# A change to a kernel

A Trainium2 kernel in raw Bass. Each change is traced through the code before it is run; then its result is given, and at the end why.

## The inputs

From the reference program:

~~~python
kernel_name = 'mk_prb_d1_jaxref_r8_12c2d6'
~~~

The reference program's inputs, by name, type and shape:

~~~text
L0_attn_hidden_states: float32 [4, 512, 512]
L0_attn_Wq: float32 [4096, 512]
L0_attn_Wk: float32 [1024, 512]
L0_attn_Wv: float32 [1024, 512]
L0_attn_Wo: float32 [512, 4096]
L0_attn_Wg: float32 [4096, 512]
L0_attn_Win: float32 [32, 512]
L0_attn_dt_bias: float32 [32]
L0_attn_A_log_bias: float32 [32]
L0_attn_gnorm_w: float32 [128]
L0_ffn_router_w: float32 [512, 16]
L0_ffn_router_b: float32 [16]
L0_ffn_router_bias: float32 [16]
L0_ffn_ew1: float32 [16, 512, 128]
L0_ffn_eb1: float32 [16, 128]
L0_ffn_ew2: float32 [16, 512, 128]
L0_ffn_eb2: float32 [16, 128]
L0_ffn_ew3: float32 [16, 128, 512]
L0_ffn_eb3: float32 [16, 512]
L0_ffn_sw1: float32 [512, 256]
L0_ffn_sb1: float32 [256]
L0_ffn_sw2: float32 [512, 256]
L0_ffn_sb2: float32 [256]
L0_ffn_sw3: float32 [256, 512]
L0_ffn_sb3: float32 [512]
~~~

## The kernel

This version passes the check below. Parts that the changes do not touch are left out, as marked.

~~~python
from contextlib import ExitStack
import numpy as np
import concourse.bass as bass
from concourse import mybir
F32 = mybir.dt.float32
F32R = mybir.dt.float32r
I32 = mybir.dt.int32
ALU = mybir.AluOpType
ACT = mybir.ActivationFunctionType
AX = mybir.AxisListType
P = 128
HID = 512
KC = HID // P
H, KV, D = 32, 8, 128
HG = H // KV
# ... lines 16 to 18 left out
ROWS = B // HALVES
NT = ROWS * NCH
NTA = HALVES * NT
TOK = NT * P
E, GROUPS = 16, 4
EG = E // GROUPS
PICKS = 2
MT = NTA * PICKS + E
RMS_EPS = 1e-5
LN_EPS = 1e-5
MASKED = -1e30
LW = H + E
STEPS = KV * ROWS
HALF_PIECES = 6 + 14 * KV + 4
# ... lines 33 to 39 stand in the diff
          gdram, xnd, xts, coefd, rld, bdram, slotmap, part, osd, out):
    ctx = ExitStack()
    with ctx:
        place = {}
        def sb(name, shape, dt=F32):
            t = ctx.enter_context(nc.sbuf_tensor(name, shape, dt))
            place[name] = (nc.sbuf_base - 4 * int(np.prod(shape[1:])), shape)
            return t
        def as_f32(name):
            offset, shape = place[name]
            return nc.alloc_sbuf_tensor_at(name + "_f32", shape, F32, offset=offset)
        def pb(name):
            return ctx.enter_context(nc.psum_tensor(name, [P, 512], F32))
        gate = sb("gate", [P, HG, 512])
        yb = sb("yb", [P, NCH, 512])
        xnh = sb("xnh", [P, KC, TOK], F32R)
        xnl = sb("xnl", [P, KC, TOK], F32R)
        wqh = sb("wqh", [P, KC, 512], F32R)
        wql = sb("wql", [P, KC, 512], F32R)
        experts = nc.alloc_sbuf_tensor_at("experts", [P, E, 1024], F32, offset=place["gate"][0])
        acc = sb("acc", [P, NT, HID])
        coef = sb("coef", [P, 4, NT, H])
        negG = coef[:, 0]
        dt = coef[:, 1]
        wdec = coef[:, 2]
        cdec = coef[:, 3]
# ... lines 66 to 75 stand in the diff
        woh = sb("woh", [P, HG, 512], F32R)
        wol = sb("wol", [P, HG, 512], F32R)
        wkvh = sb("wkvh", [P, KC, 256], F32R)
        wkvl = sb("wkvl", [P, KC, 256], F32R)
        stage = sb("stage", [P, 2, 512])
        qh = sb("qh", [P, HG, 512], F32R)
        ql = sb("ql", [P, HG, 512], F32R)
        kh = sb("kh", [P, 512], F32R)
        kl = sb("kl", [P, 512], F32R)
        knh = sb("knh", [P, 3, P], F32R)
        knl = sb("knl", [P, 3, P], F32R)
        vh = sb("vh", [P, 512], F32R)
        vl = sb("vl", [P, 512], F32R)
        vf = sb("vf", [P, 512])
# ... lines 90 to 127 left out
        khf, klf, vhf, vlf, zhf, qhf, qlf, wghf, wglf = [
            as_f32(name) for name in ("kh", "kl", "vh", "vl", "zh", "qh", "ql", "wgh", "wgl")]
        gflat, rflat, yflat, gmflat = flat(gate), flat(rs), flat(yb), flat(gm)
# ... lines 131 to 147 left out
        def xtile(t):
            if t < NT:
                return acc[:, t, :]
            return gate[:, t - NT, :] if t < NT + 4 else yb[:, t - NT - 4, :]
# ... lines 152 to 159 left out
        m12 = gflat[:, 768:1280].rearrange("p (k t n) -> p k t n", k=PICKS, t=NTA)
# ... lines 161 to 166 left out
        qflat, lflat = flat(qhf), flat(qlf)
# ... lines 168 to 173 left out
        rr, bb, ee_ = [qflat[:, 1344 + i * 32:1376 + i * 32].rearrange("p (k t) -> p k t", k=PICKS)
                       for i in range(3)]
        ri = qflat[:, 1440:1472].bitcast(I32)
        rq = qflat[:, 1472:1504]
        prod = y2[:].rearrange("p (k t n) -> p k t n", k=PICKS, t=NTA)
        cmp_t = lflat[0:1, 0:(MT - E) * (E - 1)].rearrange("p (i e) -> p i e", i=MT - E)
        ef = lflat[0:1, 768:768 + MT - E]
# ... lines 181 to 185 left out
        w12h = [flat(qh)[:, j * 1024:(j + 1) * 1024] for j in range(2)]
        w12l = [flat(ql)[:, j * 1024:(j + 1) * 1024] for j in range(2)]
        w3h = [woh[:, j, :] for j in range(2)]
        w3l = [wol[:, j, :] for j in range(2)]
        xraw = [y2[:], st[:], vf[:], cosb[:]]
        mxh = [wkvh[:, 2 * j:2 * j + 2, :].rearrange("p a b -> p (a b)").rearrange("p (k n) -> p k n", k=KC)
               for j in range(2)]
        mxl = [wkvl[:, 2 * j:2 * j + 2, :].rearrange("p a b -> p (a b)").rearrange("p (k n) -> p k n", k=KC)
               for j in range(2)]
        mth = [gmflat[:, j * P:(j + 1) * P] for j in range(2)]
        mgs = [gmflat[:, 256 + j * P:256 + (j + 1) * P] for j in range(2)]
        mht = [gmflat[:, 512 + j * P:512 + (j + 1) * P] for j in range(2)]
        mhh = [vwh[:, j * P:(j + 1) * P] for j in range(4)]
        mhl = [vwl[:, j * P:(j + 1) * P] for j in range(4)]
# ... lines 200 to 206 stand in the diff
        LG = [SC, YI]
        TZ = [(zh, zl), (wfh, wfl), (vwh, vwl), (sth, stl)]
        TOU = [OU, YE, YI, SC]
        UP = [(PJ[0], PJ[1]), (TR, CS)]
        DN = [[OU, YE, YI, SC], [YI, SC, YI, SC]]
        MX, MU, MH, MO = [PJ[0], PJ[1]], [TR, CS], SC, [OU, YE]
        def sem(name):
            return ctx.enter_context(nc.semaphore(name))
        per_step = dict(
            proj=10, tr=2, score=4, cstate=3, yinter=3, yintra=4, ssq=4, oproj=4,
            vraw=1, ropehi=5, vhi=1, knhi=1, dec=4, expg=3, vwhi=3, whi=4, sthi=3, tanh=4, ysq=4, ssqc=4,
            rsln=1, rms=1, zhi=4,
            coef=1, roperd=5, rope=5, q3lo=1, knlo=1, wsc=4, wlo=4, vwlo=3, stt=3, stlo=3, yt=3, y=4, gated=4, u=4, z=4, accd=4,
            ropelo=4, vlo=1, gmask=4, zlo=4,
        )
        LAGGED = {"oproj", "rsln", "rms", "zhi", "z", "accd", "zlo"}
        S = {k: sem("s_" + k) for k in per_step}
# ... lines 224 to 227 left out
        x_in = [sem(f"x_in{j}") for j in range(XQ)]
# ... lines 229 to 232 left out
        br_out = sem("br_out")
# ... lines 234 to 248 left out
        xts_out = [sem(f"xts_out{j}") for j in range(4)]
# ... lines 250 to 270 left out
        rsoft = sem("rsoft")
        rexp = sem("rexp")
        rk_made = sem("rk_made")
        rk_done = sem("rk_done")
        rk_read = sem("rk_read")
        slots_made = sem("slots_made")
        sc_copied = sem("sc_copied")
        sc_out = sem("sc_out")
        idx_in = sem("idx_in")
        u_up = sem("u_up")
        u_act = sem("u_act")
        u_silu = sem("u_silu")
        u_mul = sem("u_mul")
        u_hi = sem("u_hi")
# ... lines 285 to 291 stand in the diff
        m12_hi = sem("m12_hi")
        m12_lo = sem("m12_lo")
        m3_hi = sem("m3_hi")
        m3_lo = sem("m3_lo")
        mx_tr = sem("mx_tr")
        mx_hi = sem("mx_hi")
        mx_lo = sem("mx_lo")
        m_up = sem("m_up")
        m_tanh = sem("m_tanh")
        m_gs = sem("m_gs")
        m_h = sem("m_h")
        m_ht = sem("m_ht")
        mh_hi = sem("mh_hi")
# ... lines 305 to 313 stand in the diff
        def value(name, s, half, k):
            n = per_step[name]
            if name in LAGGED:
                s = s + half
            return n * (s + 1) + k
        class At:
            def __init__(self, eng, s, half):
                self.eng, self.s, self.half = eng, s, half
            def wait(self, name, k):
                self.put(S[name], value(name, self.s, self.half, k))
            def before(self, name, k):
                self.put(S[name], value(name, self.s, self.half, k - per_step[name]))
            def put(self, semaphore, count):
                if self.eng is nc.sync:
                    hold(self.eng, semaphore, count)
# ... lines 329 to 332 left out
        def hold(eng, semaphore, count):
            eng.wait_ge(semaphore, count)
            eng.sem_inc(passed, 1)
        def end_phase(eng):
            eng.drain().then_inc(phase, 1)
            hold(eng, phase, 4)
# ... lines 339 to 349 left out
        def _(sp):
            for name, n in per_step.items():
                sp.sem_inc(S[name], n)
            sp.sem_inc(wsplit_lo, 2)
            sp.sem_inc(m12_lo, 2)
            sp.sem_inc(m3_lo, 2)
            sp.sem_inc(m_dn, 4)
            def piece(half, n, src):
                hold(sp, wsplit_lo, piece_base(half) + n[0] + 1)
                sp.dma_start(stage[:, n[1], 0:src.shape[-1]], src).then_inc(stg[n[1]], 16)
            xv = x.rearrange("h t p n -> p (h t) n")
            for j in range(XQ):
                if j < 4:
                    sp.dma_start(acc[:, 2 * j:2 * j + 2, :], xv[:, 2 * j:2 * j + 2, :]).then_inc(x_in[j], 16)
                else:
                    sp.dma_start((gate, yb)[j - 4][:], xv[:, 4 * j - 8:4 * j - 4, :]).then_inc(x_in[j], 16)
                if j == 0:
# ... lines 367 to 373 stand in the diff
                if t > NT:
                    hold(sp, xt_lo, t)
                    for k in range(2):
                        hi_lo = (qh, ql)[k]
                        sp.dma_start(xts[k, :, t - 1 - NT, :], plain(hi_lo[:, (t - 1) % 4, :])).then_inc(
                            xts_out[(t - 1) % 4], 16)
                if t < NTA:
                    hold(sp, xt_made, t + 1)
                    sp.dma_start(xnd[t], xring[t % 4]).then_inc(xn_out[t % 4], 16)
            hold(sp, br_lo, 1)
            sp.dma_start(bdram[:, 0, :], plain(brh)).then_inc(br_out, 16)
            sp.dma_start(bdram[:, 1, :], plain(brl)).then_inc(br_out, 16)
            for j in range(4):
                piece(0, (2 + j, j % 2), wq[0, j])
            hold(sp, gt_copied, 1)
            for t in range(NTA):
                sp.dma_start(gdram[t // NT, :, t % NT, :], gT[t % 4 * H:(t % 4 + 1) * H, t // 4, :]).then_inc(g_out, 16)
            hold(sp, rl_made, 1)
            sp.dma_start(rld, rlog.rearrange("p t n -> p (t n)")).then_inc(cf_out, 16)
            hold(sp, cf_made, 1)
            sp.dma_start(coefd, cfall[:, :, NT:NTA, :]).then_inc(cf_out, 16)
            for j in range(4):
                hold(sp, xn_out[j], 16 * 4)
            def attention(half):
                with sp.Fori(0, KV) as kv:
                    kvn = (kv + 1) % KV
                    for b in range(ROWS):
                        s = half * STEPS + kv * ROWS + b
                        at = At(sp, s, half)
                        def gload(c):
# ... lines 404 to 411 left out
                            src = gdram[bass.ds(half, 1), bass.ds(kv * HG, HG), b * NCH + c, :]
# ... lines 413 to 415 left out
                        def att_piece(j, src):
                            piece(half, (6 + kv * 14 + j, j % 2), src)
                        def row(w, k, j):
                            return w[bass.ds(k, 1), j].rearrange("o p n -> (o p) n")
                        if b == 0:
                            att_piece(0, row(wg, kv, 0))
                            att_piece(1, row(wg, kv, 1))
                            hold(sp, g_out, 16 * NTA)
                            hold(sp, phase, 4)
                            gload(0)
                            gload(1)
                            att_piece(2, row(wg, kv, 2))
                            att_piece(3, row(wg, kv, 3))
                            gload(2)
                            att_piece(4, row(wo, kv, 0))
                            att_piece(5, row(wo, kv, 1))
                            gload(3)
                        else:
                            gload(0)
                            gload(1)
                            att_piece(6, row(wo, kv, 2))
                            att_piece(7, row(wo, kv, 3))
# ... lines 438 to 441 left out
                            att_piece(10, row(wq, kv + 1, 0))
                            att_piece(11, row(wq, kv + 1, 1))
                            att_piece(12, row(wq, kv + 1, 2))
                            att_piece(13, row(wq, kv + 1, 3))
# ... lines 446 to 448 left out
            def shared_bias(half):
                hold(sp, br_out, 48)
# ... lines 451 to 457 left out
            hold(sp, cf_out, 32)
            hold(sp, u_up, u_count(0, 0))
            sp.dma_start(rlg.rearrange("p t n -> p (t n)"), rld).then_inc(rt_in, 16)
            sp.dma_start(rtb, rtab.partition_broadcast(P)).then_inc(rt_in, 16)
            for blk in range(2):
                hold(sp, u_up, u_count(0, 2 * blk + 1))
                for j in range(4):
                    hold(sp, xts_out[j], 16 * 4)
                for k in range(2):
                    src = xts[k, :, blk * NCH:(blk + 1) * NCH, :].rearrange("p t (k n) -> p k t n", k=KC)
                    for kc in range(KC):
                        dst = plain((xnh, xnl)[k][:, kc, blk * L:(blk + 1) * L])
                        sp.dma_start(dst.rearrange("p (t n) -> p t n", t=NCH), src[:, kc]).then_inc(xn_in[blk], 16)
                if blk == 0:
                    shared_bias(0)
            for j in range(4):
                piece(1, (2 + j, j % 2), wq[0, j])
            hold(sp, u_add, 8)
            sp.dma_start(part.rearrange("t p n -> p t n"), acc[:]).then_inc(part_out, 16)
            hold(sp, part_out, 16)
            sp.dma_start(acc[:], xv[:, NT:NTA, :]).then_inc(x1_in, 16)
            attention(1)
# ... lines 480 to 486 stand in the diff
                hold(sp, m3_lo, k + 1)
                sp.dma_start(raw3[par], row[:, 1024:1536]).then_inc(m3_in[par], 16)
            def load_bias(bias, k, four):
                hold(sp, m_dn, k + 1)
                sp.dma_start(plain(mb12[four]), bias[:, 0:256]).then_inc(mb_in[four], 16)
                sp.dma_start(plain(mb3[four]), bias[:, 256:768]).then_inc(mb_in[four], 16)
            at.before("u", 4)
            load_up(0)
            load_up(1)
            at.before("expg", 3)
            at.before("gmask", 4)
            for e in range(2):
                load_down(wm[e], e, e)
# ... lines 500 to 505 left out
            hold(sp, u_up, u_count(1, 3))
            for e in range(2, E):
                load_down(wm[e], e, e % 2)
                load_bias(bdram[e], e, e % 4)
                if e + 2 < E:
                    if e + 2 == E - 4:
                        hold(sp, u_down, 2 * NT)
                    load_up(e + 2)
            hold(sp, slots_made, 1)
            with sp.Fori(E // 4, MT // 4) as q:
                for j in range(4):
                    k = q * 4 + j
                    e = sp.value_load(etab[0:1, bass.ds(k, 1)], min_val=0, max_val=E - 1)
                    load_down(wm[bass.ds(e, 1), :, :].rearrange("o p n -> (o p) n"), k, j % 2)
# ... lines 520 to 525 stand in the diff
            for t in range(NT):
                hold(sp, cb, NT + t + 1)
                sp.dma_start(out[1, t], acc[:, t, :]).then_inc(out_done, 16)
            sp.wait_ge(out_done, 16 * NTA)
        @block.gpsimd
        def _(pool):
            g = nc.gpsimd
            made = [0]
            def link(ins):
                made[0] += 1
# ... lines 536 to 545 stand in the diff
                                 pattern=[[-1, P]], channel_multiplier=1))
            link(g.affine_select(out=upper[:], in_=upper[:], compare_op=ALU.is_ge, fill=0.0, base=0,
                                 pattern=[[1, P]], channel_multiplier=-1))
            link(g.affine_select(out=amask[:], in_=amask[:], compare_op=ALU.is_ge, fill=MASKED, base=0,
                                 pattern=[[1, P]], channel_multiplier=-1))
            assert made[0] <= CONSTS
            pool.sem_inc(const_made, CONSTS - made[0])
            def split_lo(half, n, hi_out, lo_out):
                pool.wait_ge(wsplit_hi, piece_base(half) + n[0] + 1)
                g.tensor_tensor(lo_out, stage[:, n[1], 0:lo_out.shape[-1]], hi_out.bitcast(F32), ALU.subtract).then_inc(wsplit_lo, 1)
            for t in range(NTA):
                if t % NT == 0:
                    pool.wait_ge(ln_rstd, t // NT + 1)
                if t >= 4:
                    pool.wait_ge(xn_out[t % 4], 16 * (t // 4))
                    pool.wait_ge(xt_tr, t - 3)
                g.tensor_scalar(xring[t % 4], xtile(t), mv[:, t, 0:1], rstd[:, t:t + 1], ALU.subtract,
                                ALU.mult).then_inc(xt_made, 1)
# ... lines 564 to 570 left out
            pool.wait_ge(br_out, 48)
# ... lines 572 to 577 left out
            def attention(half):
                with pool.Fori(0, KV) as kv:
                    for b in range(ROWS):
                        s = half * STEPS + kv * ROWS + b
                        at = At(pool, s, half)
                        def w_lo(j, hi_out, lo_out):
                            split_lo(half, (6 + kv * 14 + j, j % 2), hi_out, lo_out)
# ... lines 585 to 616 left out
                                weight_lo(2)
                            elif j == 2:
                                gmasked(1)
                        for c in range(NCH - 1):
                            z_lo(pool, at, c + 1)
                            if c < 2:
                                gmasked(c + 2)
                            if b == 1:
                                for j in (2 * c, 2 * c + 1):
                                    if j < 2:
                                        w_lo(8 + j, wkvflat(wkvh, j), wkvflat(wkvl, j))
                                    else:
                                        w_lo(8 + j, wqh[:, j - 2, :], wql[:, j - 2, :])
                            elif half == 1 and c == 2:
# ... lines 631 to 642 stand in the diff
                for i in range(4):
                    o = slice(i * PW, (i + 1) * PW)
                    split_lo(half, (n0 + i, i % 2), wgfh[:, o], wgfl[:, o])
                for c in range(NCH):
                    z_lo(pool, at, c, *TZ[c])
                at.wait("zlo", 4)
            def h_lo(half, f):
                pool.wait_ge(u_hi, u_count(half, f))
                g.tensor_tensor(HL[f], gm[:, f % 2, :], HH[f].bitcast(F32), ALU.subtract).then_inc(u_lo, 1)
            attention(0)
            flush(0)
            h_lo(0, 0)
            g.memset(yb[:], 0.0).then_inc(cleared, 1)
            h_lo(0, 1)
            g.memset(rs[:], 1.0).then_inc(cleared, 1)
            h_lo(0, 2)
            h_lo(0, 3)
            for j in range(4):
                split_lo(1, (2 + j, j % 2), wqh[:, j, :], wql[:, j, :])
            pool.wait_ge(slots_made, 1)
            attention(1)
            flush(1)
            def gather_x(k):
# ... lines 666 to 672 stand in the diff
            for k in range(4):
# ... lines 674 to 695 stand in the diff
            def split_hi(half, n, hi_out):
                act.wait_ge(stg[n[1]], ((piece_base(half) + n[0] - n[1]) // 2 + 1) * 16)
                a.activation(hi_out, stage[:, n[1], 0:hi_out.shape[-1]], ACT.Copy).then_inc(wsplit_hi, 1)
            for dst, src in ((cosb[:], cos), (sinb[:], sin), (dtbb[:], dtb.partition_broadcast(P)),
                             (nA[:], alog.partition_broadcast(P)), (rbb[:], rb.partition_broadcast(P)),
                             (rbiasb[:], rbias.partition_broadcast(P)), (gn[:], gnw), (b1t[:], b1), (b2t[:], b2),
                             (orderb[:], order.partition_broadcast(P))):
                act.dma_start(dst, src).then_inc(const_in, 16)
            act.wait_ge(const_in, 16 * CONST_DMAS)
            act.wait_ge(const_made, CONSTS)
            a.activation(onesr[:], ones[:], ACT.Copy)
            a.activation(gn[:], gn[:], ACT.Copy, scale=0.5).then_inc(aseq, 1)
            a.activation(b1t[:], b1t[:], ACT.Copy, scale=0.5).then_inc(aseq, 1)
            a.activation(nA[:], nA[:], ACT.Exp).then_inc(aseq, 1)
# ... lines 710 to 712 left out
            for r in range(HALVES):
# ... lines 714 to 716 left out
                for t in range(r * NT, (r + 1) * NT):
                    act.wait_ge(xt_tr, t + 1)
                    if t >= NT + 4:
                        act.wait_ge(xts_out[t % 4], 32)
# ... lines 721 to 735 left out
            for j in range(4):
                act.wait_ge(xts_out[j], 64)
# ... lines 738 to 750 left out
            def attention(half):
                with act.Fori(0, KV) as kv:
                    for b in range(ROWS):
                        s = half * STEPS + kv * ROWS + b
                        at = At(act, s, half)
                        def w_hi(j, hi_out):
                            split_hi(half, (6 + kv * 14 + j, j % 2), hi_out)
# ... lines 758 to 785 left out
                        def silu_gate(c):
# ... lines 787 to 789 left out
                            a.activation(gate[:, c, :], PJ[c % 2][:], ACT.Tanh, scale=0.5).then_inc(S["tanh"], 1)
# ... lines 791 to 869 left out
            act.wait_ge(rsoft, 1)
            a.activation(sm, sm, ACT.Exp).then_inc(rexp, 1)
            h_hi(0, 1)
            for f in (2, 3):
                h_act(0, f)
                h_hi(0, f)
            act.wait_ge(u_down, NT)
            for j in range(4):
                split_hi(1, (2 + j, j % 2), wqh[:, j, :])
            act.wait_ge(cleared, 2)
            attention(1)
            flush(1)
            later = {}
            def load_number(k):
# ... lines 884 to 890 stand in the diff
                act.wait_ge(m12_lo, k + 1)
                a.activation(w12h[k % 2], raw, ACT.Copy).then_inc(m12_hi, 1)
            def w3_hi(k):
                act.wait_ge(m3_in[k % 2], 16 * (k // 2 + 1))
                a.activation(w3h[k % 2], raw3[k % 2], ACT.Copy).then_inc(m3_hi, 1)
            def x_hi(k):
                act.wait_ge(mx_tr, k + 1)
                a.activation(mxh[k % 2], MX[k % 2][:].rearrange("p (k n) -> p k n", k=KC), ACT.Copy).then_inc(mx_hi, 1)
# ... lines 899 to 909 stand in the diff
            h_hi(1, 1)
            w12_hi(0)
            h_act(1, 2)
            h_hi(1, 2)
            w12_hi(1)
            h_act(1, 3)
            h_hi(1, 3)
            x_hi(0)
            x_hi(1)
            At(act, 2 * STEPS, 1).wait("oproj", 4)
            w3_hi(0)
            act.wait_ge(u_lo, u_count(1, 3))
            act.wait_ge(slots_made, 1)
            for i in range(MT):
                if E <= i + 3 < MT:
                    load_number(i + 3)
                act.wait_ge(m_up, i + 1)
                if i >= 2:
                    act.wait_ge(m_gs, i - 1)
                a.activation(mth[i % 2], MU[i % 2][:, 0:P], ACT.Tanh, scale=0.5).then_inc(m_tanh, 1)
                if i + 2 < MT:
                    x_hi(i + 2)
                act.wait_ge(m_ht, i + 1)
                a.activation(mhh[i % 4], MH[:, 0:P], ACT.Copy, scale=0.5).then_inc(mh_hi, 1)
                if i + 2 < MT:
                    w12_hi(i + 2)
                if i:
# ... lines 937 to 946 stand in the diff
                nc.tensor.matmul(out_, a_hi, b_hi, start=first, stop=False)
                nc.tensor.matmul(out_, a_hi, b_lo, start=False, stop=False)
                return nc.tensor.matmul(out_, a_lo, b_hi, start=False, stop=last)
            pe.wait_ge(const_made, CONSTS)
            pe.wait_ge(const_in, 16 * CONST_DMAS)
            def turn_rows(t):
                pe.wait_ge(xt_made, t + 1)
                if t >= 2:
                    pe.wait_ge(xt_lo, t - 1)
                for k in range(KC):
                    ins = nc.tensor.transpose(PJ[t % 2][:, k * P:(k + 1) * P], xring[t % 4][:, k * P:(k + 1) * P],
                                              ident[:])
                ins.then_inc(xt_tr, 1)
# ... lines 960 to 992 left out
            def attention(half):
                with pe.Fori(0, KV) as kv:
                    for b in range(ROWS):
                        s = half * STEPS + kv * ROWS + b
# ... lines 997 to 1000 left out
                        def weights(n):
                            pe.wait_ge(wsplit_lo, piece_base(half) + kv * 14 + 6 + n + 2)
# ... lines 1003 to 1173 left out
            def turn_x(k):
                pe.wait_ge(mx_in[k % 4], 16 * (k // 4 + 1))
# ... lines 1176 to 1181 left out
            def expert_up(i):
                pe.wait_ge(mx_lo, i + 1)
                pe.wait_ge(m12_lo, i + 1 + 2)
                pe.wait_ge(mb_in[i % 4], 32 * (i // 4 + 1))
# ... lines 1186 to 1192 left out
                nc.tensor.matmul(bank, onesr[0:2, :], mb12[i % 4], start=False, stop=True).then_inc(m_up, 1)
# ... lines 1194 to 1198 left out
            def expert_down(i):
                pe.wait_ge(mh_lo, i + 1)
                pe.wait_ge(m3_lo, i + 1 + 2)
                if i >= 2:
                    pe.wait_ge(m_ev, i - 1)
# ... lines 1204 to 1218 left out
            for i in range(MT):
                expert_up(i)
                if i + 2 < MT:
# ... lines 1222 to 1225 left out
            expert_down(MT - 1)
        @block.vector
        def _(dve):
            v = nc.vector
            n = [0]
            dve.wait_ge(const_made, CONSTS)
            dve.wait_ge(const_in, 16 * CONST_DMAS)
            def link(ins):
                n[0] += 1
                ins.then_inc(dseq, 1)
                dve.wait_ge(dseq, n[0])
            def bc(ap, shape, axis):
                return ap.unsqueeze(axis).broadcast_to(shape)
            def stats(t):
                dve.wait_ge(x_in[t // 2 if t < NT else t // 4 + 2], 16)
# ... lines 1241 to 1248 left out
            def low_parts(t):
                dve.wait_ge(xt_hi, t + 1)
                if t >= NT + 4:
                    dve.wait_ge(xts_out[t % 4], 32)
# ... lines 1253 to 1277 left out
            link(v.tensor_scalar(dd, zz, -1.0, None, ALU.mult))
# ... lines 1279 to 1293 left out
            link(v.tensor_tensor(ll, ll, ee, ALU.mult))
            link(v.tensor_tensor(ll, ll, dd, ALU.mult))
            link(v.scalar_tensor_tensor(cf[1], zz, 0.0, ll, ALU.max, ALU.add))
            link(v.tensor_scalar(gg, cf[1], -1.0, None, ALU.mult))
            v.tensor_tensor(gg, gg, bc(nA[:], [P, NTA, H], 1), ALU.mult).then_inc(g_made, 1)
# ... lines 1299 to 1302 left out
            v.tensor_scalar(cf[0], gc3, -1.0, None, ALU.mult).then_inc(gcum_made, 1)
# ... lines 1304 to 1308 left out
            link(v.tensor_tensor(cf[2], cf[2], cf[1], ALU.mult))
# ... lines 1310 to 1312 left out
            def late_z(at, c):
                at.wait("rms", 1)
                at.before("u", c + 1)
                v.scalar_tensor_tensor(yb[:, c, :], yb[:, c, :], gn[:, 0:1], rs[:, c, :], ALU.mult,
                                       ALU.mult).then_inc(S["z"], 1)
# ... lines 1318 to 1321 left out
            def attention(half):
                with dve.Fori(0, KV) as kv:
                    for b in range(ROWS):
                        s = half * STEPS + kv * ROWS + b
# ... lines 1326 to 1328 left out
                        def rope(i, bank):
# ... lines 1330 to 1344 left out
                            v.tensor_tensor(t1[:], PJ[bank][:], cosb[:], ALU.mult)
                            v.tensor_tensor(t2[0:hd, slot, :], PJ[bank][hd:D, :], sinb[0:hd, :], ALU.mult)
                            v.tensor_tensor(t2[hd:D, slot, :], PJ[bank][0:hd, :], sinb[hd:D, :],
                                            ALU.mult).then_inc(S["roperd"], 1)
                            at.wait("roperd", i + 1)
                            v.tensor_tensor(t2[:, slot, :], t1[:], t2[:, slot, :], ALU.add).then_inc(S["rope"], 1)
                        def weigh(c):
                            at.wait("score", c + 1)
                            at.wait("dec", c + 1)
                            for h in range(HG):
                                hs = slice(h * P, (h + 1) * P)
                                ins = v.scalar_tensor_tensor(gm[:, c % 2, hs], SC[:, hs], head(1, c, h),
                                                             gm[:, c % 2, hs], ALU.mult, ALU.mult)
                            ins.then_inc(S["wsc"], 1)
                        def vw_lo(c):
                            at.wait("vwhi", c + 1)
                            for h in range(HG):
                                hs = slice(h * P, (h + 1) * P)
                                ins = v.scalar_tensor_tensor(vwl[:, hs], vf[:, c * P:(c + 1) * P], head(2, c, h),
                                                             vwh[:, hs].bitcast(F32), ALU.mult, ALU.subtract)
                            ins.then_inc(S["vwlo"], 1)
                        v.tensor_copy(hcoef[:, b], coef[:, :, b * NCH:(b + 1) * NCH, bass.ds(kv * HG, HG)]).then_inc(
                            S["coef"], 1)
                        at.wait("coef", 1)
                        def gated(c):
                            at.wait("tanh", c + 1)
                            v.scalar_tensor_tensor(gate[:, c, :], gate[:, c, :], 1.0, PJ[c % 2][:], ALU.add,
                                                   ALU.mult).then_inc(S["gated"], 1)
# ... lines 1373 to 1391 left out
                        for c in range(NCH):
# ... lines 1393 to 1403 left out
                            if c < 3:
# ... lines 1405 to 1407 left out
                                else:
                                    at.wait("sthi", c)
                                    at.wait("stt", c)
                                    for h in range(HG):
                                        hs = slice(h * P, (h + 1) * P)
                                        ins = v.scalar_tensor_tensor(st[:, hs], st[:, hs], head(3, c, h),
                                                                     CS[:, hs], ALU.mult, ALU.add)
                                    ins.then_inc(S["stt"], 1)
                            if c:
                                at.wait("yinter", c)
                                at.wait("expg", c)
                                v.tensor_tensor(yb[:, c, :], YE[:], yb[:, c, :], ALU.mult).then_inc(S["yt"], 1)
# ... lines 1420 to 1433 left out
                        for c in range(NCH):
# ... lines 1435 to 1440 left out
                            v.tensor_tensor(yv, yv, gate[:, :, c * P:(c + 1) * P], ALU.mult).then_inc(S["u"], 1)
# ... lines 1442 to 1449 left out
            def h_mul(half, f):
                gv = gm[:, f % 2, :]
                dve.wait_ge(u_act, u_count(half, f))
                v.scalar_tensor_tensor(gv, gv, 1.0, t2[:, f % 2, :], ALU.add, ALU.mult).then_inc(u_silu, 1)
                dve.wait_ge(u_silu, u_count(half, f))
                v.scalar_tensor_tensor(gv, UP[f % 2][1][:], b2t[:, f % 2:f % 2 + 1], gv, ALU.add,
                                       ALU.mult).then_inc(u_mul, 1)
# ... lines 1457 to 1461 left out
            def best_two(first, second, vals, m, rest, work):
                shape = [P, NTA, m]
                left = vals
                for i, pick in enumerate((first, second)):
                    link(v.tensor_reduce(mx1[:, :, 0], left, AX.X, ALU.max))
                    link(v.tensor_tensor(work, left, mx1.broadcast_to(shape), ALU.is_equal))
                    link(v.tensor_tensor(work, work, bc(orderb[:, 0:m], shape, 1), ALU.mult))
                    link(v.tensor_reduce(mx1[:, :, 0], work, AX.X, ALU.max))
                    link(v.tensor_tensor(pick, work, mx1.broadcast_to(shape), ALU.is_equal))
                    if i == 0:
                        link(v.scalar_tensor_tensor(rest, pick, MASKED, vals, ALU.mult, ALU.add))
# ... lines 1473 to 1477 left out
            def route_groups():
# ... lines 1479 to 1481 left out
                link(v.tensor_tensor(sc_, sm, rcp1.broadcast_to([P, NTA, E]), ALU.mult))
# ... lines 1483 to 1487 left out
                link(v.tensor_scalar(keep, keep, -MASKED, MASKED, ALU.mult, ALU.add))
# ... lines 1489 to 1495 left out
            def over_picks(t):
                return t.unsqueeze(1).broadcast_to([P, PICKS, NTA, E])
            def route_slots():
# ... lines 1499 to 1514 left out
                link(v.tensor_tensor(cmp_e, ntl.unsqueeze(1).broadcast_to([P, E, E]),
                                     below.rearrange("p (e k) -> p e k", e=E), ALU.mult))
                summed(base_e, cmp_e)
                link(v.tensor_tensor(end_e, base_e, ntl, ALU.add))
                link(v.tensor_tensor(prod, m12, over_picks(pos), ALU.mult))
# ... lines 1520 to 1522 left out
                for table, result in ((base_e, bb), (numbers, ee_)):
                    for k in range(PICKS):
                        ins = v.tensor_tensor(prod[:, k], m12[:, k], table.unsqueeze(1).broadcast_to([P, NTA, E]),
                                              ALU.mult)
                    link(ins)
                    summed(result, prod)
                link(v.tensor_tensor(prod, m12, over_picks(sc_), ALU.mult))
                summed(gates[:].rearrange("p (t k) -> p k t", k=PICKS), prod)
# ... lines 1531 to 1536 left out
                link(v.scalar_tensor_tensor(bflat, rq, 1.0, bflat, ALU.min, ALU.mult))
                link(v.tensor_tensor(bflat, bflat, eflat, ALU.add))
                link(v.scalar_tensor_tensor(bflat, rflat2, float(MT), bflat, ALU.mult, ALU.add))
                link(v.scalar_tensor_tensor(bflat, rq, float(1 - P * MT), bflat, ALU.mult, ALU.add))
                link(v.tensor_copy(slots[:].rearrange("p (t k) -> p k t", k=PICKS), bb))
                link(v.tensor_tensor(cmp_t, tileno[0:1, 0:MT - E].unsqueeze(2).broadcast_to([1, MT - E, E - 1]),
                                     end_e[0:1, 0:E - 1].unsqueeze(1).broadcast_to([1, MT - E, E - 1]), ALU.is_ge))
                summed(ef, cmp_t)
                v.tensor_copy(etab[:, E:MT], ef).then_inc(slots_made, 1)
# ... lines 1546 to 1576 left out
            def w12_low(k):
                dve.wait_ge(m12_hi, k + 1)
                if k < E:
                    raw = experts[:, k, :]
                else:
                    raw = experts[:, bass.ds(later[k], 1), :].rearrange("p o n -> p (o n)")
                v.tensor_tensor(w12l[k % 2], raw, plain(w12h[k % 2]), ALU.subtract).then_inc(m12_lo, 1)
# ... lines 1584 to 1592 left out
            for i in range(MT):
                if E <= i + 3 < MT:
                    load_number(i + 3)
                dve.wait_ge(m_tanh, i + 1)
                v.scalar_tensor_tensor(mgs[i % 2], mth[i % 2], 1.0, MU[i % 2][:, 0:P], ALU.add, ALU.mult).then_inc(
# ... lines 1598 to 1601 left out
                v.tensor_tensor(mht[i % 2], mgs[i % 2], MU[i % 2][:, P:2 * P], ALU.mult).then_inc(m_h, 1)
                if i + 2 < MT:
                    x_low(i + 2)
                dve.wait_ge(mh_hi, i + 1)
                v.scalar_tensor_tensor(mhl[i % 4], MH[:, 0:P], 0.5, plain(mhh[i % 4]), ALU.mult,
                                       ALU.subtract).then_inc(mh_lo, 1)
                if i + 2 < MT:
                    w12_low(i + 2)
                if i + 1 < MT:
                    w3_low(i + 1)
            def add_picked(t):
                if t < NT:
                    tile = partb[t]
                    dve.wait_ge(part_in, 16 * NT)
# ... lines 1616 to 1627 stand in the diff
_OUT = (HALVES, NT, P, HID)
def kernel(**inputs):
    import concourse.bacc as bacc
    from concourse.bass_utils import run_bass_kernel_spmd
    a = {k: np.asarray(w) for k, w in inputs.items()}
    att = {k[8:]: w for k, w in a.items() if k.startswith("L0_attn_")}
    ffn = {k[7:]: w for k, w in a.items() if k.startswith("L0_ffn_")}
    def by_group(w, n):
        return w.reshape(KV, n, KC, P).transpose(0, 2, 3, 1)
    inv = (np.float32(1.0) / np.float32(10000.0) ** (np.arange(0, D, 2, dtype=np.float32) / np.float32(D)))
    ang = inv.astype(np.float32)[:, None] * np.arange(L, dtype=np.float32)[None, :]
    cos, sin = np.cos(ang).astype(np.float32), np.sin(ang).astype(np.float32)
    def up(ws):
        w = ws.reshape(HID, 2, P).transpose(1, 0, 2)
        return w.reshape(2, KC, P, P).transpose(0, 2, 1, 3).reshape(2, P, HID)
    shared = np.concatenate([up(ffn["sw1"]), up(ffn["sw2"]), ffn["sw3"].reshape(2, P, HID)], axis=2)
    slice0 = np.concatenate([shared[0], np.zeros((P, HID), np.float32)], axis=1).reshape(1, P, KC, 512).transpose(0, 2, 1, 3)
    w12 = np.concatenate([ffn["ew1"], ffn["ew2"]], axis=2).reshape(E, KC, P, 2 * P).transpose(0, 2, 1, 3)
    wm = np.concatenate([w12.reshape(E, P, KC * 2 * P), ffn["ew3"]], axis=2)
    brow = np.concatenate([
        np.concatenate([ffn["eb1"], ffn["eb2"], ffn["eb3"]], axis=1),
        np.concatenate([np.zeros((1, 2 * P), np.float32), ffn["sb3"].reshape(1, HID)], axis=1)])
    rows = np.arange(E)
    rtab = np.concatenate([(rows + 1) * P, (rows[:, None] > rows[None, :]).reshape(-1), np.arange(MT)]).astype(np.float32)
    arrays = dict(
        x=att["hidden_states"].reshape(HALVES, NT, P, HID),
        wq=np.concatenate([by_group(att["Wq"], HG * D), slice0]),
        wg=by_group(att["Wg"], HG * D),
        wkv=np.concatenate([by_group(att["Wk"], D), by_group(att["Wv"], D)], axis=3)
        .reshape(KV, 2, 2, P, 2 * D).transpose(0, 1, 3, 2, 4).reshape(KV, 2, P, 4 * D),
        wo=att["Wo"].reshape(HID, KV, HG, D).transpose(1, 2, 3, 0),
        wlog=np.concatenate([att["Win"].T, ffn["router_w"]], axis=1).reshape(KC, P, LW).transpose(1, 0, 2),
        dtb=att["dt_bias"], alog=att["A_log_bias"], gnw=att["gnorm_w"].reshape(D, 1),
        order=np.arange(E, 0, -1).astype(np.float32),
        rb=ffn["router_b"], rbias=ffn["router_bias"],
        ws1=shared[1], wm=wm, brow=brow,
        b1=ffn["sb1"].reshape(2, P).T, b2=ffn["sb2"].reshape(2, P).T, rtab=rtab,
        cos=np.concatenate([cos, cos]), sin=np.concatenate([-sin, sin]),
    )
    nc = bacc.Bacc("TRN2", target_bir_lowering=False, num_devices=1)
    feed, args = {}, {}
    for name, w in arrays.items():
        w = np.ascontiguousarray(w)
        feed[f"in_{name}"] = w
        args[name] = nc.dram_tensor(f"in_{name}", w.shape, mybir.dt.from_np(w.dtype), kind="ExternalInput").ap()
    def scratch(name, shape, dt=F32):
        return nc.dram_tensor(name, shape, dt, kind="Internal").ap()
    args["gdram"] = scratch("decay_exponents", (HALVES, H, NT, P))
    args["xnd"] = scratch("normalised", (NTA, P, HID))
    args["xts"] = scratch("turned", (2, P, NT, HID))
# ... lines 1678 to 1686 stand in the diff
    return np.asarray(r.results[0]["out"]).reshape(B, L, HID)
~~~

## The check

Each version is built for the chip and then run in the instruction-level simulator with its race detector on. The run must end, and the outputs must be finite and agree with the reference within bounds. A version can fail by a data race, a semaphore race, a deadlock, NaN or inf, wrong values, a read of memory that it has not written, or a refusal by the build. The simulator fills memory that was never written with NaN and refuses most reads of bytes that still belong to an earlier tile.

## Change 1, to the kernel above

~~~diff
--- before.py
+++ after.py
@@ -33,7 +33,7 @@
 SECOND_BASE = 120
 PW = 3 * 512 // 4
 XQ = 6
-CONSTS = 15
+CONSTS = 17
 CONST_DMAS = 10
 RT = E + E * E + MT
 def build(nc, x, order, wq, wg, wkv, wo, wlog, dtb, alog, gnw, rb, rbias, ws1, wm, brow, b1, b2, rtab, cos, sin,
@@ -66,10 +66,10 @@
         hcoef = sb("hcoef", [P, ROWS, 4, NCH, HG])
         slots = sb("slots", [P, NTA * PICKS], I32)
         gates = sb("gates", [P, NTA * PICKS])
-        tokid = sb("tokid", [P, NTA], I32)
+        pairs = sb("pairs", [P, NTA * PICKS, 2], I32)
         sidx = sb("sidx", [P, 2 * PICKS], I32)
-        stok = sb("stok", [P, 2], I32)
-        idxt = sb("idxt", [P, MT], I32)
+        spair = sb("spair", [P, 2 * PICKS, 2], I32)
+        idxt = sb("idxt", [P, MT, 2], I32)
         etab = sb("etab", [1, MT], I32)
         wgh = sb("wgh", [P, KC, 512], F32R)
         wgl = sb("wgl", [P, KC, 512], F32R)
@@ -200,7 +200,7 @@
         mo = [rs[:, j, :] for j in range(4)]
         mb12 = [stl[0:2, 0:256], stl[0:2, 256:512], flat(knh)[0:2, 0:256], flat(knl)[0:2, 0:256]]
         mb3 = [t[0:2, j, :] for t in (woh, wol) for j in (2, 3)]
-        picked = [gate[:, j, :] for j in range(4)] + [qhf[:, j, :] for j in range(4)]
+        picked = [experts[:, t, :] for t in range(NTA)]
         partb = [t[:, j, :] for t in (wghf, wglf) for j in range(4)]
         PJ = [pb("PJ0"), pb("PJ1")]
         SC, TR, YI, YE, CS, OU = [pb(n) for n in ("SC", "TR", "YI", "YE", "CS", "OU")]
@@ -285,7 +285,6 @@
         u_lo = sem("u_lo")
         u_down = sem("u_down")
         u_add = sem("u_add")
-        m12_in = [sem(f"m12_in{j}") for j in range(4)]
         m3_in = [sem("m3_in0"), sem("m3_in1")]
         mb_in = [sem(f"mb_in{j}") for j in range(4)]
         mx_in = [sem(f"mx_in{j}") for j in range(4)]
@@ -305,9 +304,10 @@
         mh_lo = sem("mh_lo")
         m_dn = sem("m_dn")
         m_ev = sem("m_ev")
+        m12_in, m12_from = x_in, 16
         part_in = sem("part_in")
-        mo_out, mo_from = xts_out, 32 * 2
-        pk_in, pk_from = mx_in, 16 * (MT // 4)
+        mo_out = [sem(f"mo_out{j}") for j in range(4)]
+        pk_in = [(done, 16 * (MT // 4)) for done in mx_in] + [(done, 32 * (MT // 4)) for done in mb_in]
         cb_one = sem("cb_one")
         cb = sem("cb")
         out_done = sem("out_done")
@@ -367,7 +367,7 @@
                     hold(sp, const_made, CONSTS)
                     sp.dma_start(wlraw, wlog).then_inc(wl_in, 16)
             sp.dma_start(brraw, brow).then_inc(br_in, 16)
-            sp.dma_start(slotmap.rearrange("(p i) o -> p (i o)", p=P), idxt[:]).then_inc(br_out, 16)
+            sp.dma_start(slotmap.rearrange("(p i) o -> p i o", p=P), idxt[:]).then_inc(br_out, 16)
             for j in range(2):
                 piece(0, (j, j % 2), wkv[0, j])
             for t in range(NTA + 1):
@@ -480,7 +480,7 @@
             shared_pieces(1)
             at = At(sp, 2 * STEPS, 1)
             hold(sp, sc_out, 16 * 4 * KV)
-            sp.dma_start(idxt[:], slotmap.rearrange("(p i) o -> p (i o)", p=P)).then_inc(idx_in, 16)
+            sp.dma_start(idxt[:], slotmap.rearrange("(p i) o -> p i o", p=P)).then_inc(idx_in, 16)
             def load_up(e):
                 sp.dma_start(experts[:, e, :], wm[e, :, 0:1024]).then_inc(m12_in[e % 4], 16)
             def load_down(row, k, par):
@@ -520,6 +520,12 @@
                     load_bias(bdram[bass.ds(e, 1), :, :].rearrange("o r n -> (o r) n"), k, j)
             for t in range(NT):
                 sp.dma_start(partb[t], part[t]).then_inc(part_in, 16)
+            for j in range(4):
+                hold(sp, mo_out[j], 16 * (MT // 4))
+            hold(sp, m12_lo, MT + 2)
+            results = osd[0:NTA * PICKS * P, :].rearrange("(t p k) n -> t p (k n)", p=P, k=PICKS)
+            for t in range(NTA):
+                sp.dma_start(experts[:, t, :], results[t]).then_inc(pk_in[t // 2][0], 16)
             for t in range(NT):
                 hold(sp, cb, t + 1)
                 sp.dma_start(out[0, t], partb[t]).then_inc(out_done, 16)
@@ -536,10 +542,13 @@
                 ins.then_inc(const_made, 1)
                 pool.wait_ge(const_made, made[0])
             link(g.memset(idxt[:], 0))
+            link(g.iota(idxt[:, :, 1], [[0, MT]], base=NTA * PICKS * P, channel_multiplier=1))
             for t, v in ((ones, 1.0), (ident, 0.0), (upper, 1.0), (amask, 0.0), (lneps, LN_EPS),
                          (rmseps, RMS_EPS), (one, 1.0)):
                 link(g.memset(t[:], v))
-            link(g.iota(tokid[:], [[P, NTA]], base=0, channel_multiplier=1))
+            for k in range(2):
+                link(g.iota(pairs[:, :, k].rearrange("p (t c) -> p t c", c=PICKS), [[(k + 1) * P, NTA], [k, PICKS]],
+                            base=0, channel_multiplier=k + 1))
             for t in (woh, wol):
                 link(g.memset(t[:].bitcast(F32), 0.0))
             link(g.affine_select(out=ident[:], in_=ident[:], compare_op=ALU.not_equal, fill=1.0, base=0,
@@ -631,12 +640,12 @@
                                 hold(pool, sc_out, 16 * 4 * (kv + 1))
                             elif half == 1 and c == 0:
                                 g.tensor_copy(sidx[:], slots[:, bass.ds(kv * 4, 4)]).then_inc(sc_copied, 1)
-                                g.tensor_copy(stok[:], tokid[:, bass.ds(kv * 2, 2)]).then_inc(sc_copied, 1)
+                                g.tensor_copy(spair[:], pairs[:, bass.ds(kv * 4, 4), :]).then_inc(sc_copied, 1)
                                 hold(pool, sc_copied, (kv + 1) * 2)
                                 for k in range(2 * PICKS):
                                     g.indirect_dma_start(
                                         slotmap, bass.IndirectOffsetOnAxis(ap=sidx[:, k:k + 1], axis=0),
-                                        stok[:, k // 2:k // 2 + 1], None).then_inc(sc_out, 16)
+                                        spair[:, k, :], None).then_inc(sc_out, 16)
             def flush(half):
                 at = At(pool, half * STEPS + STEPS, half)
                 n0 = 6 + 14 * KV
@@ -666,7 +675,7 @@
                 if k >= 4:
                     pool.wait_ge(mx_tr, k - 3)
                 g.indirect_dma_start(xraw[k % 4], None, xnd.rearrange("t p n -> (t p) n"),
-                                     bass.IndirectOffsetOnAxis(ap=idxt[:, k:k + 1], axis=0)).then_inc(mx_in[k % 4], 16)
+                                     bass.IndirectOffsetOnAxis(ap=idxt[:, k, 0:1], axis=0)).then_inc(mx_in[k % 4], 16)
             pool.wait_ge(idx_in, 16)
             pool.wait_ge(u_up, u_count(1, 0))
             At(pool, 2 * STEPS, 1).before("u", 4)
@@ -674,22 +683,16 @@
                 gather_x(k)
             for f in range(4):
                 h_lo(1, f)
-            for k in range(4, MT):
-                gather_x(k)
-            def gather_picked(t):
-                if t >= 4:
-                    pool.wait_ge(cb, t - 3)
-                for k in range(PICKS):
-                    r = (PICKS * t + k) % 8
-                    g.indirect_dma_start(picked[r], None, osd.rearrange("p i n -> (p i) n"),
-                                         bass.IndirectOffsetOnAxis(ap=slots[:, PICKS * t + k:PICKS * t + k + 1],
-                                                                   axis=0)).then_inc(pk_in[t % 4], 16)
-            pool.wait_ge(m_up, MT)
-            pool.wait_ge(m12_lo, MT + 2)
-            for j in range(4):
-                pool.wait_ge(mo_out[j], mo_from + 16 * (MT // 4))
-            for t in range(NTA):
-                gather_picked(t)
+            def scatter_rows(i):
+                pool.wait_ge(m_ev, i + 1)
+                g.indirect_dma_start(osd, bass.IndirectOffsetOnAxis(ap=idxt[:, i, 1:2], axis=0), mo[i % 4],
+                                     None).then_inc(mo_out[i % 4], 16)
+            for i in range(MT):
+                if i + 4 < MT:
+                    gather_x(i + 4)
+                if i:
+                    scatter_rows(i - 1)
+            scatter_rows(MT - 1)
         @block.scalar
         def _(act):
             a = nc.scalar
@@ -884,7 +887,7 @@
                 later[k] = act.value_load(etab[0:1, k:k + 1], min_val=0, max_val=E - 1)
             def w12_hi(k):
                 if k < E:
-                    act.wait_ge(m12_in[k % 4], 16 * (k // 4 + 1))
+                    act.wait_ge(m12_in[k % 4], m12_from + 16 * (k // 4 + 1))
                     raw = experts[:, k, :]
                 else:
                     raw = experts[:, bass.ds(later[k], 1), :].rearrange("p o n -> p (o n)")
@@ -899,11 +902,8 @@
             def evict(i):
                 act.wait_ge(m_dn, i + 1 + 4)
                 if i >= 4:
-                    act.wait_ge(mo_out[i % 4], mo_from + 16 * (i // 4))
+                    act.wait_ge(mo_out[i % 4], 16 * (i // 4))
                 a.activation(mo[i % 4], MO[i % 2][:], ACT.Copy).then_inc(m_ev, 1)
-            def store(i):
-                act.wait_ge(m_ev, i + 1)
-                act.dma_start(osd[:, i, :], mo[i % 4]).then_inc(mo_out[i % 4], 16)
             h_act(1, 0)
             h_hi(1, 0)
             h_act(1, 1)
@@ -937,10 +937,7 @@
                     evict(i - 1)
                 if i + 1 < MT:
                     w3_hi(i + 1)
-                if i:
-                    store(i - 1)
             evict(MT - 1)
-            store(MT - 1)
         @block.tensor
         def _(pe):
             def mm3(out_, a_hi, a_lo, b_hi, b_lo, first, last):
@@ -1616,12 +1613,12 @@
                 else:
                     tile = acc[:, t - NT, :]
                     dve.wait_ge(u_add, t + 1)
-                dve.wait_ge(pk_in[t % 4], pk_from + 32 * (t // 4 + 1))
+                done, earlier = pk_in[t // 2]
+                dve.wait_ge(done, earlier + 32)
                 for k in range(PICKS):
-                    r = (PICKS * t + k) % 8
                     if k:
                         dve.wait_ge(cb_one, t + 1)
-                    v.scalar_tensor_tensor(tile, picked[r], gates[:, PICKS * t + k:PICKS * t + k + 1], tile, ALU.mult,
+                    v.scalar_tensor_tensor(tile, picked[t][:, k * HID:(k + 1) * HID], gates[:, PICKS * t + k:PICKS * t + k + 1], tile, ALU.mult,
                                            ALU.add).then_inc((cb_one, cb)[k], 1)
             for t in range(NTA):
                 add_picked(t)
@@ -1678,9 +1675,9 @@
     args["coefd"] = scratch("coefs", (P, 4, NT, H))
     args["rld"] = scratch("router_logits", (P, NTA * E))
     args["bdram"] = scratch("bias_rows", (E + 1, 2, 768))
-    args["slotmap"] = scratch("slot_tokens", (P * MT, 1), I32)
+    args["slotmap"] = scratch("slot_tokens", (P * MT, 2), I32)
     args["part"] = scratch("first_half", (NT, P, HID))
-    args["osd"] = scratch("expert_rows", (P, MT, HID))
+    args["osd"] = scratch("expert_rows", ((NTA * PICKS + 1) * P, HID))
     args["out"] = nc.dram_tensor("out", _OUT, F32, kind="ExternalOutput").ap()
     build(nc, **args)
     r = run_bass_kernel_spmd(nc, [feed], core_ids=[0])
~~~

### Trace

1. Hunks in order.
- CONSTS goes from 15 to 17.
- `tokid`, `stok` and `idxt [P,MT]` become `pairs [P,32,2]`, `spair [P,4,2]` and `idxt [P,48,2]`.
- `picked` becomes 16 rows of `experts`.
- `m12_in` becomes `x_in` with offset 16. `mo_out` becomes four fresh semaphores. `pk_in` becomes eight pairs over `mx_in` and `mb_in`.
- The slotmap store and load become three-dimensional.
- SP gains waits on `mo_out` and `m12_lo`, then 16 loads of `results[t]` into `experts`.
- Pool gains three iotas and loses one. It scatters `spair` rows, gathers with `idxt[:, k, 0:1]`, and runs `scatter_rows` in place of `gather_picked`.
- ACT loses `store`; `evict` loses its offset.
- DVE waits on `pk_in[t // 2]`.
- `slotmap` becomes (6144,2) and `osd` becomes (4224,512).

2. Constants. The links are memset `idxt`, iota, seven memsets, two iotas, `woh`/`wol`, and three affine selects: 1+1+7+2+2+3 = 16. The assert allows 17, and `sem_inc(const_made, CONSTS - made[0])` supplies the last one. Each `link` waits for its own count, so the iota over `idxt[:, :, 1]` follows the memset.

3. Are the pair values right? For k=0 the iota gives 128t+p at both picks. For k=1 it gives 256t+c+2p. At t=0, p=0 that is 0,1; at t=7, p=5 it is 1802,1803; at t=15, p=127 it is 4094,4095. `results` has row 256t+2p+k, so `picked[t][:, k*512:(k+1)*512]` meets `gates[:, 2t+k]`. These integers are small enough for an fp32 path. The views fit too: `results[t]` is [128,1024], the same as `experts[:, t, :]`.

4. Slot scatter. `spair[:, k, :]` is [128,2] against slotmap rows of 2, with offsets `sidx[:, k:k+1]`. kv=0 copies pairs 0..3 and kv=7 copies 28..31. `hold(pool, sc_copied, (kv + 1) * 2)` orders the copies before the DMAs. `hold(pool, sc_out, 16 * 4 * (kv + 1))` frees `spair` for the next trip. Unfilled slots keep the initial pair (0, 4096+p), which SP stored from `idxt`; `pool.wait_ge(br_out, 48)` stands in front of the scatters.

5. `x_in` as `m12_in`. Each of `x_in[0..3]` stands at 16 after the input load. Load e=0 brings it to 32, and `w12_hi(0)` waits for 16+16 = 32. e=12 gives 80, and the wait is 16+64 = 80. The early `stats` waits for 16 lie long before `load_up(0)`. Can e=0 and e=4 mix? `load_up(4)` follows `load_down(2)`, which holds `m3_lo` 3. That count needs the first `w3_hi`, which follows `w12_hi(0)` on ACT. The count is sound.

6. `pk_in` counts. `mx_in[j]` gets 12 gathers, 192. `mb_in[j]` gets 12 loads of 32, 384. Loads t=2j and t=2j+1 add 32 together, and DVE waits `earlier + 32`, which means both. Can a result load meet an earlier wait? SP first holds `mo_out[j]` at 16*12 = 192 for all four. Those include scatter 47, behind `m_ev` 48, so PE has passed all its waits on these semaphores. `mx_in` starts at zero under Pool DMAs and later takes SP increments; the Trainium skill (DMA: Bandwidth & Descriptors) asks for zero at first DMA use, which holds here.

7. Loads over `experts`. The last readers are `w12_hi(47)` and `w12_low(47)`. `m12_lo` is 2 at the start and gains 48, so `hold(sp, m12_lo, MT + 2)` waits for 50, all of them. The extent is gate 2048, yb 2048, xnh and xnl 4096 each, wqh and wql 2048 each: 16384 floats, which is 16*1024. It spills onto nothing else.

8. Is there a cycle between Pool, ACT and PE? At i=0 Pool gathers x 4, needing `mx_tr` 1. At i=1 it gathers 5 and scatters 0 on `m_ev` 1. `evict(4)` needs `mo_out[0]` 16, from scatter 0. At i=20 Pool needs `mx_tr` 21 for gather 24 and `m_ev` 20 for scatter 19. At i=43 it gathers 47 and scatters 42. At i=47 it scatters 46, and then 47 follows. Some PE lines are left out, but the printed ACT loop copies x two ahead (`x_hi(i + 2)`) while evicting i-1, so gather i+4, needing only turn i, does not block scatter i-1. No cycle shows.

9. Scatter operands. `mo[i % 4]` is [128,512] in SBUF, and the offsets are `idxt[:, i, 1:2]`. The largest row is 4096+127 = 4223, inside 4224. Inside one DMA every index is unique: real rows are distinct and the spare row depends on p. That meets the skill's rule on repeated destination indices within one indirect DMA.

10. What about repeats across DMAs? There are 4096 picks and 48*128 = 6144 slots, so 2048 slots carry a spare index. Sixteen experts need at most 16 partial tiles, and any tile beyond the used ones is wholly spare. The pigeonhole is simple: 2048 spare slots fall on 128 rows, 16 per row on average, each time from different DMAs. For two unused tiles such as 46 and 47, when both are empty, each of partitions 0..127 writes row 4096+p twice.

11. What orders scatter 46 and scatter 47? Scatter 47 is preceded on Pool by `pool.wait_ge(m_ev, 48)`. `m_ev` 48 comes from `evict(47)`, which waits for `mo_out[3]` 16*11, scatter 43. Nothing waits for scatter 46, which counts on `mo_out[2]`. Up to four scatters may be in flight. The skill's DMA page says two DMAs through the same engine or queue are not ordered, and that only a completion semaphore orders them. So these are two writes to the same DRAM bytes that nothing orders. `results` stops at row 4096, so the values read back are untouched; the conflict is in the spare rows alone.

12. Was this present before? The old `store(i)` wrote `osd[:, i, :]`, disjoint for each i. The slotmap scatters, also several in flight, use unique slots. The overlap is new, so passing scatters do not vouch for it.

13. Rest. The tensor sizes grow by 192+24+192 = 408 bytes per partition; the total cannot be formed. The semaphore count is unchanged: four removed, four added. DVE's two adds per tile keep the `cb_one` wait.

14. Weighing. Values, counts and waits for the real rows close. The one fault is the unordered writes to the spare rows 4096..4223 by neighbouring scatters. The access arises on any routing that leaves neighbouring tiles short on one partition, which the 2048 spare slots make near certain. The doubt is whether the detector follows indirect destinations row by row and treats one Pool queue as unordered. The forecast is a data race; the nearest alternative is a pass, since no reader touches those rows.

Verdict before the run: it fails with a data race (chance of passing: 45 in 100).

### Result

The version failed with a data race.

~~~text
RaceCondition: Single-core race (core 0)
WRITE(expert_rows) without proper synchronization with prior op WRITE(expert_rows) that updates mo_out0 to 16, but this WRITE only waited on mo_out0 >= 0. Both are SDMA packets (numbered per (queue, engine) ring, over the whole run, in the order their producers registered them): prior is packet #38 on SWDGE queue 0 (qPoolDynamic) engine 0; current is packet #40 on SWDGE queue 0 (qPoolDynamic) engine 0: same ring (engine 0), but no packet from #38 up to (not including) #40 carries DMB or WB, and a bit on the later packet itself orders nothing before it. Remedy: DMB or WB on the earlier packet ( [cut]
Prior Instruction I-1827 :  PL DMACopy out=[dt.float32@expert_rows_set:[[512, 4224], [1, 512]]] in=[dt.float32@rs_set:[[2048, 128], [1, 512]], dt.int32@idxt_set+1:[[96, 128], [1, 1]], R[Pool_last_index_1825]] queue=qPoolDynamic mode=Copy oob_is_err=True cce_op=AluOpType.bypass single_packet=False ant_dge_precooked=False  update:S[mo_out0]+=16
Current Instruction I-1835 :  PL DMACopy out=[dt.float32@expert_rows_set:[[512, 4224], [1, 512]]] in=[dt.float32@rs_set+512:[[2048, 128], [1, 512]], dt.int32@idxt_set+3:[[96, 128], [1, 1]], R[Pool_last_index_1833]] queue=qPoolDynamic mode=Copy oob_is_err=True cce_op=AluOpType.bypass single_packet=False ant_dge_precooked=False  update:S[mo_out1]+=16
~~~

## Trying a fix

Step 11 found it, for a later pair. The message names scatters 0 and 1: prior I-1827 reads `idxt_set+1` and updates `mo_out0`; current I-1835 reads `idxt_set+3` and waited only for `mo_out0 >= 0`. Their packets #38 and #40 share a ring, which does not order these two writes.

~~~diff
--- before.py
+++ after.py
@@ -686,4 +686,6 @@
             def scatter_rows(i):
                 pool.wait_ge(m_ev, i + 1)
+                if i:
+                    pool.wait_ge(mo_out[(i - 1) % 4], 16 * ((i - 1) // 4 + 1))
                 g.indirect_dma_start(osd, bass.IndirectOffsetOnAxis(ap=idxt[:, i, 1:2], axis=0), mo[i % 4],
                                      None).then_inc(mo_out[i % 4], 16)
~~~

Scatter i now waits for the full count of scatter i-1: `mo_out[0]` 16 before scatter 1, `mo_out[2]` 192 before scatter 47. Transitively every pair is ordered, whatever rows they share. Scatter i+4 is issued later, so no increment runs ahead of a wait. The awaited DMA is already issued, so no cycle arises, and no space is added. The remaining risk is a hidden fault in the later loads over `experts` or the shared semaphores, whose counts close. Chance of passing: 86 in 100.

The patched version stopped with an error in the simulator.

~~~text
RuntimeError: Attempt to update semaphore #227 mx_in0 but it's being used by a software dma
~~~

### A second try, on top of the first

The first race is no longer reported; another fault that it hid now shows. The new message names `mx_in0`, used by a software DMA. Pool's `gather_x` adds 16 to `mx_in[k % 4]` in each of 48 gathers, so its DMAs hold these semaphores. The change built the first four entries of `pk_in` from `mx_in` and moved the final loads to SP, whose hardware DMA of `results[0]` then tries to add to `mx_in[0]`. Tiles 0 to 7 all do this. A repair has to give them semaphores that only SP's DMAs raise. `mb_in` already meets that. So does `m12_in`, which is `x_in`: each of its first four gets 16 from the input and 16 from each of four `load_up` calls, 80 in all. Reusing them adds no semaphore and leaves the loads on SP.

~~~diff
--- before.py
+++ after.py
@@ -308,5 +308,5 @@
         part_in = sem("part_in")
         mo_out = [sem(f"mo_out{j}") for j in range(4)]
-        pk_in = [(done, 16 * (MT // 4)) for done in mx_in] + [(done, 32 * (MT // 4)) for done in mb_in]
+        pk_in = [(done, m12_from + 16 * (E // 4)) for done in m12_in[:4]] + [(done, 32 * (MT // 4)) for done in mb_in]
         cb_one = sem("cb_one")
         cb = sem("cb")
~~~

DVE now waits for 80 + 32 = 112 on `x_in[0..3]`, reached only after both loads of a pair. All earlier waits on them, the last for 80 in `w12_hi`, lie before `m12_lo` 50, which SP holds before the loads. `mb_in` keeps 384 + 32, raised by SP alone, and `mo_out` is raised by Pool alone. The risk is a further hidden fault in the result reads or final sums; no space is added. Chance of passing: 88 in 100.

The patched version passed the check.

The run confirms both repairs together, in the simulator; the patched version was not run on a chip. The patch cures both faults but adds more order than needed: each scatter waits for the one before it, though real rows never overlap. It gives up overlap between scatters, and later `gather_x` calls queue behind the wait. The second cause asks for semaphores "that only SP's DMAs raise"; the message bars only one used by a software DMA. That try's claims that all earlier waits on `x_in[0..3]` lie before the loads, and that SP alone raises `x_in` and `mb_in`, rest partly on left-out lines.

## Why change 1 failed

The spare destinations come from `iota(idxt[:, :, 1], [[0, MT]], base=NTA * PICKS * P, channel_multiplier=1)`, which gives 4096+p in every tile. Slots that no pick fills keep that row, so two tiles short on the same partition write the same row of `osd`. The first wait on a scatter's completion is in `evict(4)`, too late for neighbours. By the Trainium skill's page on DMA, only the completion semaphore orders such writes. The old `store(i)` was protected by its separate column `osd[:, i, :]`.

The second rule is in the simulator's refusal: a semaphore in use by Pool's software DMAs may not be raised by a DMA of SP, which is a hardware one. The message names the semaphore and not the instruction; the last patch, which only moves the counts of these loads off `mx_in`, bears the reading out. Before the change `gather_picked` raised `mx_in` from Pool too, so the kinds never mixed there. The runs do not show what a chip would do with the mixture.

On a chip either write may land last, but `results` reads only `osd[0:NTA * PICKS * P, :]`, rows 0..4095. The contested rows are never read, so the output is unharmed by this pair; not run.

The trace in hindsight. The forecast of a data race was right. Steps 10 and 11 decided it: repeated spare rows, then no wait between neighbouring scatters. They worked the pair 46 and 47, conditional on both tiles being empty; the race was reported for an earlier pair with the same missing wait.

The result settles one doubt of step 14: the checker does not take one Pool queue as order between two writes. The slot scatters, also several in flight but on unique slots, drew no report, which suggests that indirect destinations are judged by row.

Step 6 saw `mx_in` pass from Pool's DMAs to SP's and tested only its counts and its zero start, so it missed the second fault. Step 14's "The one fault" was false for the same reason. Step 8 rested partly on left-out PE lines.

To carry over. When per-tile stores become indirect scatters with a dump row for unfilled slots, check that dump indices are unique across every scatter in flight, not only within one DMA, or that a completion wait separates the scatters. When a DMA moves from Pool to SP, check also which kind of DMA already uses its semaphore.
